# A change to a kernel

A Trainium2 kernel in raw Bass. Each change is traced through the code before it is run; then its result is given, and at the end why.

## The kernel

This version passes the check below. Parts that the changes do not touch are left out, as marked.

~~~python
from contextlib import ExitStack
import concourse.bass as bass
# ... lines 3 to 8 stand in the diff
ACT = mybir.ActivationFunctionType
AX_X = mybir.AxisListType.X
P = 128
EPS = 1e-5
MASKED = -1e10
TOP_K = 2
ROW = 2
def flamingo_gated_layer(nc, x, ctx_in, mask, g_xattn, g_ffn, Wq, bq, Wk, bk, Wv, bv, Wfc, bfc,
                         gate_kernel, w0, w1, wo, out):
    B, S, D = x.shape
    K2 = ctx_in.shape[1]
    HD = 16
    H = D // HD
    QT = S // P
    NT = B * QT
    DC = D // P
    E, _, F = w0.shape
    FC = F // P
    scale = float(HD) ** -0.5
# ... lines 28 to 35 left out
    HK = H * K2
    CH = -(-HK // P)
    first_head = [min(P * c // K2, H - 3) for c in range(CH)]
    VW = HD + 1
    T_GROUPS = [(0, 4), (4, 8), (8, CH)]
    REGION = NT + 1
    MOE_T = NT * TOP_K + E
    SPARE = MOE_T - NT * TOP_K + 1
    RW = D + ROW
    routed = nc.dram_tensor("routed_rows", [(E * REGION + SPARE) * P, RW], F32, kind="Internal").ap()
# ... lines 46 to 68 stand in the diff
        masked = sb("masked", [P, B * K2], BF16)
        own_i = sb("own_i", [P, HC], I32)
# ... lines 71 to 76 stand in the diff
        head_of = sb("head_of", [P, CH, 3])
        token_id = sb("token_id", [P, NT])
        token_i = sb("token_i", [P, NT], I32)
        expert_i = sb("expert_i", [P, 2, E], I32)
# ... lines 81 to 83 left out
        pad_rows = sb("pad_rows", [P, RW])
        pad_i = sb("pad_i", [P, 1], I32)
        xb = sb("xb", [P, 2, QT, D])
        xg = sb("xg", [P, 2, QT, D])
# ... lines 88 to 94 stand in the diff
        mrow = sb("mrow", [P, 2, K2], BF16)
        vbd = sb("vbd", [P, 2, CH, 3, VW])
        prob = sb("prob", [P, 2, CH * P])
        probT = sb("probT", [P, CH, P])
        mx = sb("mx", [P, 2, H])
        rden = sb("rden", [P, H])
        on = sb("on", [P, D])
# ... lines 102 to 136 left out
        tile_i = sb("tile_i", [P, MOE_T], I32)
        tile_f = sb("tile_f", [P, MOE_T])
        past = sb("past", [P, MOE_T, E])
# ... lines 140 to 157 stand in the diff
        psG = ps("psG", [P, 512])
# ... lines 159 to 164 stand in the diff
        wT_ps, wT_sb, tanh_done, valid_done = sem("wT_ps"), sem("wT_sb"), sem("tanh_done"), sem("valid_done")
        stat1, mvar1, eps1, rstd1, xn_done = sem("stat1"), sem("mvar1"), sem("eps1"), sem("rstd1"), sem("xn_done")
# ... lines 167 to 172 stand in the diff
        stat2, mvar2, eps2, rstd2, xn2_done = sem("stat2"), sem("mvar2"), sem("eps2"), sem("rstd2"), sem("xn2_done")
        n2T_ps, n2T_sb, g_ps, r_ps = sem("n2T_ps"), sem("n2T_sb"), sem("g_ps"), sem("r_ps")
        l_cp, l_max, l_idx, l_idf, l_oh, l_any, gap_done = (
            sem(n) for n in ("l_cp", "l_max", "l_idx", "l_idf", "l_oh", "l_any", "gap_done"))
        egap_done, w_sum, w_rec, w_one, w_done = (sem(n) for n in ("egap_done", "w_sum", "w_rec", "w_one", "w_done"))
        pos_done, base_done, pick_done, slotf_done, slot_done = (
            sem(n) for n in ("pos_done", "base_done", "pick_done", "slotf_done", "slot_done"))
# ... lines 180 to 188 stand in the diff
        LOOPS = B // UNR
        PEELED = 2
        def batches(eng, body):
            for b in range(PEELED * UNR):
                body(b, b % UNR, b // UNR)
            with eng.Fori(PEELED, LOOPS - 1) as it:
# ... lines 195 to 198 left out
        def tiles(eng, body, n=MOE_T, unroll=4):
            for u in range(unroll):
                body(u, u, 0)
            with eng.Fori(1, n // unroll - 1) as it:
                for u in range(unroll):
                    body(it * unroll + u, u, it)
            for u in range(unroll):
                body(n - unroll + u, u, n // unroll - 1)
        def known(v, least):
            return not isinstance(v, int) or v >= least
        def below(v, end):
            return not isinstance(v, int) or v < end
        def after(eng, *waits):
            for done, v in waits:
                eng.wait_ge(done, v)
            if waits:
                eng.sem_inc(passed[eng.engine], 1)
        block = ctx.enter_context(nc.Block())
        @block.sync
        def _(sp):
            def load_batch(b, u):
                sp.dma_start(xb[:, u], x_t[b] if isinstance(b, int) else x_t[bass.ds(b, 1)].rearrange("o p t d -> p (o t) d")).then_inc(x_in[u], 16)
                sp.dma_start(cb[:, u], ctx_in[b] if isinstance(b, int) else ctx_in[bass.ds(b, 1)].rearrange("o k d -> k (o d)")).then_inc(ctx_in_s[u], 16)
            sp.dma_start(xb[:, 0], x_t[0]).then_inc(x_in[0], 16)
            sp.dma_start(cb[:, 0], ctx_in[0]).then_inc(ctx_in_s[0], 16)
            for n, w in enumerate((Wk, Wq, Wv, Wfc)):
                sp.dma_start(raw[:, n], w.rearrange("(c p) d -> p c d", p=P)).then_inc(raw_in, 16)
            load_batch(1, 1)
            sp.dma_start(mask_sb, mask.rearrange("b k -> (b k)").rearrange("(o n) -> o n", o=1).to_broadcast([P, B * K2])).then_inc(mask_in, 16)
# ... lines 228 to 237 stand in the diff
                sp.dma_start(dst, x1[:, slot_]).then_inc(x1_out[slot_], 16)
            def batch(b, u, n):
                if known(b, 1):
                    store_x1(b * QT - 1, 1)
                if below(b, B - 2):
                    after(sp, (xn_done, b + 1))
                    after(sp, (xg_done, QT * (b + 1)))
# ... lines 245 to 250 stand in the diff
            for done in scattered:
                sp.wait_ge(done, 32 * NT // 4)
            for e in range(E):
                r = sp.value_load(base_i[0:1, e:e + 1], min_val=e * REGION * P, max_val=e * REGION * P + NT * P)
                sp.dma_start(routed[bass.ds(r, P), :], pad_rows[:]).then_inc(pad_out, 16)
            for s in range(SPARE):
                t0 = (E * REGION + s) * P
                sp.dma_start(routed[t0:t0 + P, :], pad_rows[:]).then_inc(pad_out, 16)
# ... lines 259 to 270 stand in the diff
            gp.dma_start(gates[:, 1:2], gf.to_broadcast([P, 1])).then_inc(gates_in, 16)
            gp.dma_start(bfc_rows[:], bfc.rearrange("(o d) -> o d", o=1).to_broadcast([P, D])).then_inc(const_in, 16)
            with nc.allow_non_contiguous_dma(reason="biases, one word a partition"):
                for n, v in enumerate((bq, bk, bv)):
                    for a in range(DC):
                        gp.dma_start(bias[:, n, a:a + 1], v[a * P:(a + 1) * P].rearrange("(q o) -> q o", o=1)).then_inc(const_in, 16)
            gp.iota(head_i[:], [[P, CH], [-K2, H]], base=0, channel_multiplier=1).then_inc(iota_done, 1)
            gp.iota(own_i[:], [[-HD, HC]], base=0, channel_multiplier=1).then_inc(iota_done, 1)
            gp.iota(token_i[:], [[P, NT]], base=0, channel_multiplier=1).then_inc(iota_done, 1)
            gp.iota(expert_i[:], [[0, 2], [1, E]], base=0, channel_multiplier=0).then_inc(iota_done, 1)
            gp.iota(tile_i[:], [[1, MOE_T]], base=0, channel_multiplier=0).then_inc(iota_done, 1)
            gp.iota(pad_i[:], [[0, 1]], base=NT * P, channel_multiplier=1).then_inc(iota_done, 1)
            gp.memset(ident[:], 0.0).then_inc(iota_done, 1)
            gp.memset(upper[:], 1.0).then_inc(iota_done, 1)
            gp.wait_ge(iota_done, N_IOTA)
            gp.affine_select(out=ident[:], in_=ident[:], compare_op=ALU.not_equal, fill=1.0, base=0,
                             pattern=[[-1, P]], channel_multiplier=1).then_inc(ident_done, 1)
            gp.affine_select(out=upper[:], in_=upper[:], compare_op=ALU.is_gt, fill=0.0, base=0,
                             pattern=[[1, P]], channel_multiplier=-1).then_inc(ident_done, 1)
            def rstd_1(b):
                after(gp, (mvar1, QT * (b + 1)))
                gp.tensor_scalar(ve1[:], mv1[:, :, 1], EPS, 1.0, ALU.add, ALU.mult).then_inc(eps1, 1)
                gp.wait_ge(eps1, b + 1)
                gp.tensor_tensor(rs1[:], ve1[:], half_neg[:], ALU.pow).then_inc(rstd1, 1)
            def spread_keys(b, u):
                after(gp, *([(s_ps, QT * (b - 1))] if known(b, 2) else []))
                gp.tensor_copy(mrow[0:1, u], masked[0:1, bass.ds(b * K2, K2)]).then_inc(mrow_done, 1)
                gp.wait_ge(k_sb, DC * (b + 1))
                for c in range(DC):
                    gp.tensor_tensor(kbd[:, u, c], kT[:, c].rearrange("p (o k) -> p o k", o=1).to_broadcast([P, HC, K2]),
                                     own[:].rearrange("p (h o) -> p h o", o=1).to_broadcast([P, HC, K2]), ALU.mult).then_inc(kbd_done, 1)
            def residual(b, u, n):
# ... lines 303 to 305 left out
                for t in range(QT):
                    gp.tensor_tensor(xg[:, u, t], xb[:, u, t], bfc_rows[:], ALU.add).then_inc(xg_done, 1)
# ... lines 308 to 313 left out
            def rstd_2(i):
                after(gp, (mvar2, i + 1))
                gp.tensor_scalar(ve2[:], mv2[:, 1:2], EPS, 1.0, ALU.add, ALU.mult).then_inc(eps2, 1)
                gp.wait_ge(eps2, i + 1)
                gp.tensor_tensor(rs2[:], ve2[:], half_neg[:, 0:1], ALU.pow).then_inc(rstd2, 1)
            def number_rows(i, u4):
                after(gp, (xn2_done, i + 1))
                gp.tensor_copy(rows[:, u4, :, D], token_id[:, bass.ds(i, 1)].to_broadcast([P, TOP_K])).then_inc(row_id, 1)
            def scatter(i, u4):
                after(gp, (slot_done, i + 1), (w_done, i + 1), (row_copy, i + 1), (row_id, i + 1))
                for k in range(TOP_K):
                    gp.indirect_dma_start(out=routed, out_offset=bass.IndirectOffsetOnAxis(ap=slot[:, u4, k:k + 1], axis=0),
                                          in_=rows[:, u4, k, :], in_offset=None).then_inc(scattered[u4], 16)
            def batch(b, u, n):
                for t in range(QT):
                    i = b * QT + t
                    u4 = u * QT + t
# ... lines 331 to 338 left out
                    if known(i, 3):
                        scatter(i - 3, (u4 - 3) % 4)
                    if t == 1 and below(b, B - 2):
                        spread_keys(b + 2, u)
            batches(gp, batch)
            rstd_2(NT - 1)
# ... lines 345 to 357 stand in the diff
        def _(act):
            act.wait_ge(gates_in, 32)
            act.activation(tanhg[:], gates[:], ACT.Tanh).then_inc(tanh_done, 1)
            for n, name in enumerate(("wk", "wq", "wv", "wfc")):
                act.wait_ge(wT_ps, n + 1)
                act.copy(wT[name][:].rearrange("p c d -> p (c d)"), banks4[:, n]).then_inc(wT_sb, 1)
            act.wait_ge(const_in, 16 * CONST_LOADS)
            def ctx_evac(b):
# ... lines 366 to 374 stand in the diff
            def q_evac(b, u):
                act.wait_ge(q_ps, b + 1)
                for a in range(DC):
                    act.activation(qT[:, u, a], psA[:, a * S:(a + 1) * S], ACT.Identity, bias=bias[:, 0, a:a + 1]).then_inc(q_sb, 1)
            def t_evac(i, g):
# ... lines 380 to 383 left out
                act.copy(probT[:, c0:c1].rearrange("p c q -> p (c q)"), psT[:, 0:(c1 - c0) * P]).then_inc(t_sb, 1)
            def exp_scores(i, t):
                act.wait_ge(s_sub, 2 * (i + 1))
                act.activation(prob[:, t, 0:HK], prob[:, t, 0:HK], ACT.Exp, scale=scale).then_inc(p_done, 1)
            def n2_evac(i):
                act.wait_ge(n2T_ps, i + 1)
                act.copy(xn2T[:].rearrange("p c q -> p (c q)"), psG[:, 0:D]).then_inc(n2T_sb, 1)
            def exp_gap(i):
                act.wait_ge(gap_done, i + 1)
                act.activation(egap[:], gap[:], ACT.Exp).then_inc(egap_done, 1)
            def o_evac(i):
# ... lines 395 to 406 stand in the diff
                for t in range(QT):
                    i = b * QT + t
                    u4 = u * QT + t
                    if known(i, 1):
                        o_evac(i - 1)
                    t_evac(i, 0)
# ... lines 413 to 420 stand in the diff
                    if t == 0 and below(b, B - 1):
                        q_evac(b + 1, 1 - u)
                    if t == 1 and below(b, B - 2):
                        ctx_evac(b + 2)
                    if t == 0 or below(b, B - 1):
# ... lines 426 to 431 stand in the diff
            exp_gap(NT - 2)
            copy_row(NT - 1, 3)
            n2_evac(NT - 1)
# ... lines 435 to 459 stand in the diff
            dve.memset(pad_rows[:, 0:D], 0.0).then_inc(dv_const, 1)
            dve.memset(pad_rows[:, D + 1:D + 2], 0.0).then_inc(valid_done, 1)
            dve.memset(half_neg[:], -0.5).then_inc(valid_done, 1)
            dve.memset(ones[:], 1.0).then_inc(valid_done, 1)
            dve.memset(one_e[:], 1.0).then_inc(valid_done, 1)
            dve.wait_ge(iota_done, N_IOTA)
            dve.tensor_copy(pad_rows[:, D:D + 1], pad_i[:]).then_inc(valid_done, 1)
            dve.tensor_copy(token_id[:], token_i[:]).then_inc(valid_done, 1)
            dve.tensor_copy(expert_f[:], expert_i[:]).then_inc(valid_done, 1)
            dve.tensor_copy(tile_f[:], tile_i[:]).then_inc(valid_done, 1)
            dve.tensor_copy(head_f[:], head_i[:]).then_inc(valid_done, 1)
            dve.tensor_copy(own_f[:], own_i[:]).then_inc(valid_done, 1)
            dve.wait_ge(valid_done, 10)
            dve.tensor_scalar(head_lt[:], head_f[:], K2 - 0.5, None, ALU.is_lt).then_inc(valid_done, 1)
            dve.tensor_scalar(own_lt[:], own_f[:], HD - 0.5, None, ALU.is_lt).then_inc(valid_done, 1)
            dve.tensor_scalar(region0[:], expert_f[:, 0], float(REGION * P), None, ALU.mult).then_inc(valid_done, 1)
            dve.tensor_scalar(base[:], expert_f[:, 0], float(REGION * P), None, ALU.mult).then_inc(valid_done, 1)
            dve.wait_ge(valid_done, 14)
            dve.scalar_tensor_tensor(out=own[:], in0=own_f[:], scalar=-0.5, in1=own_lt[:], op0=ALU.is_gt, op1=ALU.mult).then_inc(valid_done, 1)
            dve.scalar_tensor_tensor(out=head_f[:], in0=head_f[:], scalar=-0.5, in1=head_lt[:], op0=ALU.is_gt, op1=ALU.mult).then_inc(valid_done, 1)
            dve.wait_ge(valid_done, 16)
            for c in range(CH):
                dve.tensor_copy(head_of[:, c], head_f[:, c, first_head[c]:first_head[c] + 3]).then_inc(valid_done, 1)
            dve.wait_ge(valid_done, 16 + CH)
            for u in range(2):
                dve.tensor_copy(vbd[:, u, :, :, HD], head_of[:]).then_inc(valid_done, 1)
            dve.wait_ge(mask_in, 16)
            dve.tensor_scalar(valid[:], mask_sb, 0, None, ALU.not_equal).then_inc(valid_done, 1)
            dve.tensor_scalar(masked[:], mask_sb, 0, MASKED / scale, ALU.is_equal, ALU.mult).then_inc(valid_done, 1)
            dve.wait_ge(const_in, 16 * CONST_LOADS)
            dve.wait_ge(tanh_done, 1)
# ... lines 491 to 497 stand in the diff
                if known(b, 1):
                    dve.wait_ge(rstd1, b)
                for t in range(QT):
                    dve.bn_stats(st1[:, t], xb[:, u, t]).then_inc(stat1, 1)
                after(dve, (stat1, QT * (b + 1)))
                for t in range(QT):
                    dve.bn_aggr(mv1[:, t], st1[:, t]).then_inc(mvar1, 1)
            def norm_1(b, u):
# ... lines 506 to 509 left out
                for t in range(QT):
                    m = dve.tensor_scalar(xn[:, t], xb[:, u, t], mv1[:, t, 0:1], rs1[:, t:t + 1], ALU.subtract, ALU.mult)
                m.then_inc(xn_done, 1)
            def k_evac(b):
                dve.wait_ge(k_ps, b + 1)
                if known(b, 1):
                    dve.wait_ge(kbd_done, DC * b)
# ... lines 517 to 522 stand in the diff
                                  psA[:, 0:CH * 3 * HD].rearrange("p (n d) -> p n d", d=HD),
                                  head_of[:].rearrange("p c (h o) -> p (c h) o", o=1).to_broadcast([P, CH * 3, HD]), ALU.mult).then_inc(v_sb, 1)
            def softmax_shift(i, t):
# ... lines 526 to 532 left out
                for sv, h0, n, k in parts:
                    dve.tensor_tensor(prob[:, t, h0 * K2:(h0 + n * k) * K2].rearrange("p (n h k) -> p n h k", n=n, k=K2), sv,
                                      mx[:, t, h0:h0 + n * k].rearrange("p (n h o) -> p n h o", n=n, o=1).to_broadcast([P, n, k, K2]),
                                      ALU.subtract).then_inc(s_sub, 1)
            def o_norm(i):
                dve.wait_ge(o_ps, i + 1)
                ov = psB[:, 0:H * VW].rearrange("p (h d) -> p h d", d=VW)
                dve.reciprocal(rden[:], ov[:, :, HD]).then_inc(o_rec, 1)
                dve.wait_ge(o_rec, i + 1)
                dve.tensor_tensor(on[:].rearrange("p (h d) -> p h d", d=HD), ov[:, :, 0:HD],
                                  rden[:].rearrange("p (h o) -> p h o", o=1).to_broadcast([P, H, HD]), ALU.mult).then_inc(o_sb, 1)
            def residual_1(i, u, t, b):
# ... lines 545 to 548 left out
                dve.scalar_tensor_tensor(out=x1[:, t], in0=psB[:, 0:D], scalar=tanhg[:, 0:1], in1=xg[:, u, t], op0=ALU.mult, op1=ALU.add).then_inc(x1_done, 1)
# ... lines 550 to 553 left out
            def norm_2(i, t, u4, n):
                dve.wait_ge(rstd2, i + 1)
                dve.wait_ge(mvar2, i + 1)
                if known(n, 1):
                    dve.wait_ge(scattered[u4], 32 * n)
                dve.tensor_scalar(rows[:, u4, 0, 0:D], x1[:, t], mv2[:, 0:1], rs2[:, 0:1], ALU.subtract, ALU.mult).then_inc(xn2_done, 1)
            def choose(i):
                dve.wait_ge(g_ps, i + 1)
                dve.tensor_copy(logit[:], psG[:, D:D + E]).then_inc(l_cp, 1)
# ... lines 563 to 568 left out
                dve.tensor_tensor(gap[:], top[:, 1:2], top[:, 0:1], ALU.subtract).then_inc(gap_done, 1)
# ... lines 570 to 572 left out
                dve.tensor_tensor(chosen[:], expert_f[:], topf[:].rearrange("p (k o) -> p k o", o=1).to_broadcast([P, TOP_K, E]), ALU.is_equal).then_inc(l_oh, 1)
                dve.wait_ge(l_oh, i + 1)
                dve.tensor_tensor(chosen_any[:], chosen[:, 0], chosen[:, 1], ALU.add).then_inc(l_any, 1)
            def place(i, u4):
                dve.wait_ge(r_ps, i + 1)
                dve.tensor_tensor(pos[:], psG[:, D + E:D + 2 * E], base[:], ALU.add).then_inc(pos_done, 1)
                dve.wait_ge(egap_done, i + 1)
                dve.tensor_scalar(wsum[:], egap[:], 1.0, None, ALU.add).then_inc(w_sum, 1)
                dve.wait_ge(pos_done, i + 1)
                dve.tensor_tensor(base[:], psG[:, D + 2 * E:D + 3 * E], base[:], ALU.add).then_inc(base_done, 1)
                dve.tensor_tensor(picked[:], chosen[:], pos[:].rearrange("p (o e) -> p o e", o=1).to_broadcast([P, TOP_K, E]), ALU.mult).then_inc(pick_done, 1)
# ... lines 584 to 586 left out
                dve.tensor_reduce(slotf[:], picked[:], AX_X, ALU.add).then_inc(slotf_done, 1)
                dve.wait_ge(w_rec, i + 1)
                dve.tensor_tensor(rows[:, u4, 0, D + 1:D + 2], wrec[:], tanhg[:, 1:2], ALU.mult).then_inc(w_one, 1)
                dve.wait_ge(slotf_done, i + 1)
                dve.tensor_copy(slot[:, u4], slotf[:]).then_inc(slot_done, 1)
# ... lines 592 to 602 stand in the diff
            def batch(b, u, n):
                for t in range(QT):
                    i = b * QT + t
                    u4 = u * QT + t
                    if t == 0 or below(b, B - 1):
                        softmax_shift(i + 1, 1 - t)
                    if known(i, 1):
                        residual_1(i - 1, u if t else 1 - u, 1 - t, b if t else b - 1)
# ... lines 611 to 627 stand in the diff
            norm_2(NT - 1, 1, 3, LOOPS - 1)
            place(NT - 2, 2)
            choose(NT - 1)
            place(NT - 1, 3)
            steps = [0]
            def step(m):
                m.then_inc(tab, 1)
                steps[0] += 1
                dve.wait_ge(tab, steps[0])
# ... lines 637 to 649 left out
            step(dve.tensor_tensor(past[:], past[:], skip[:].rearrange("p (o e) -> p o e", o=1).to_broadcast([P, MOE_T, E]), ALU.mult))
            step(dve.tensor_reduce(tblk[:], past[:], AX_X, ALU.add))
            step(dve.tensor_tensor(tblk[:], tblk[:], tile_f[:], ALU.add))
            step(dve.tensor_copy(tblk_i[:], tblk[:]))
            dve.engine_nop().then_inc(tab_done, 1)
# ... lines 655 to 678 stand in the diff
            pe.wait_ge(raw_in, 16 * 4)
            for n in range(4):
                for c in range(DC):
                    for o in range(DC):
                        m = pe.transpose(banks4[:, n, (c * DC + o) * P:(c * DC + o + 1) * P], raw[:, n, o, c * P:(c + 1) * P], ident[:])
                m.then_inc(wT_ps, 1)
            def ctx_T(b, u, n):
                pe.wait_ge(ctx_in_s[u], 16 * (n + 1))
                if known(b, 1):
                    pe.wait_ge(k_sb, DC * b)
                for c in range(DC):
# ... lines 690 to 699 stand in the diff
                if known(b, 1):
                    pe.wait_ge(v_sb, b)
                for c in range(DC):
                    for t in range(QT):
                        m = pe.transpose(psA[:, c * S + t * P:c * S + (t + 1) * P], xn[:, t, c * P:(c + 1) * P], ident[:])
                m.then_inc(xT_ps, 1)
            def queries(b):
                pe.wait_ge(xT_sb, b + 1)
                for a in range(2):
# ... lines 709 to 726 stand in the diff
                pe.wait_ge(mrow_done, b + 1)
                if known(i, 1):
                    pe.wait_ge(s_sub, 2 * i)
                for n, h, k in S_BANKS:
                    pe.matmul(psS[:, n, 0:k * K2], ones[0:1, :], mrow[0:1, u].rearrange("p (o k) -> p o k", o=1).to_broadcast([1, k, K2]),
# ... lines 732 to 779 left out
            def rank(i):
                pe.wait_ge(l_any, i + 1)
                pe.matmul(psG[:, D + E:D + 2 * E], upper[:], chosen_any[:], start=True, stop=True)
                pe.matmul(psG[:, D + 2 * E:D + 3 * E], ones[:], chosen_any[:], start=True, stop=True).then_inc(r_ps, 1)
            pe.wait_ge(wT_sb, 4)
            pe.wait_ge(dv_const, 2)
            pe.wait_ge(gate_in, 16)
            ctx_T(0, 0, 0)
# ... lines 788 to 795 stand in the diff
            scores(1, 0, 1, 0)
            def batch(b, u, n):
                more = below(b, B - 1)
                for t in range(QT):
                    i = b * QT + t
                    u4 = u * QT + t
# ... lines 802 to 804 left out
                    if known(i, 2):
                        n2_T(i - 2, (u4 - 2) % 4)
                    if known(i, 1):
# ... lines 808 to 819 stand in the diff
                    if known(i, 2):
                        rank(i - 2)
                    if t == 1 and below(b, B - 2):
# ... lines 823 to 829 left out
            gate(NT - 2)
            rank(NT - 2)
# ... lines 832 to 880 stand in the diff
            g_T(MOE_T - 1, 3)
            down(MOE_T - 1, 3, expert_of(MOE_T - 1))
# ... lines 883 to 886 left out
def kernel(**inputs):
# ... lines 888 to 897 left out
    B, S, D = inputs["x"].shape
# ... lines 899 to 902 left out
~~~

## The check

Each version is built for the chip and then run in the instruction-level simulator with its race detector on. The run must end, and the outputs must be finite and agree with the reference within bounds. A version can fail by a data race, a semaphore race, a deadlock, NaN or inf, wrong values, a read of memory that it has not written, or a refusal by the build. The simulator fills memory that was never written with NaN and refuses most reads of bytes that still belong to an earlier tile. The race detector takes semaphore waits and drains, with what follows from them, as order. Queue order serves between TensorE's matmuls and transposes, except in the row-tile case below; on another engine it does not order a compute instruction's write after an earlier compute instruction's read, whatever the distance. It also counts as data races, when nothing orders them, two engines on one PSUM bank and 32-partition quadrant, reads included; two matmuls from different row tiles of one tiling mode into one bank and quadrant; and two Pool instructions in which different Q7 cores both read or both write the same 16 partitions, the cores being counted from each operand's start partition. A wait on an engine's compute instruction covers its earlier compute instructions. Most reads of SBUF or PSUM bytes last written under another tensor's name are refused, padding included.

## Change 1, to the kernel above

~~~diff
--- before.py
+++ after.py
@@ -3,6 +3,7 @@
 from concourse import mybir
 F32 = mybir.dt.float32
 BF16 = mybir.dt.bfloat16
+F32R = mybir.dt.float32r
 I32 = mybir.dt.int32
 U32 = mybir.dt.uint32
 ALU = mybir.AluOpType
@@ -46,23 +47,38 @@
     x_t = x.rearrange("b (t p) d -> b p t d", p=P)
     gx = g_xattn.rearrange("(o a) -> o a", o=1)
     gf = g_ffn.rearrange("(o a) -> o a", o=1)
-    with ExitStack() as ctx:
+    NQ = E * DC
+    QW = 2 * F + FC // DC * D
+    FR = QW // F
+    assert FR == 3 and FC // DC * D == F and NQ == B // 2
+    EARLY = 2 * DC
+    split_w = nc.dram_tensor("split_weights", [NQ, P, 2 * QW], F32, kind="Internal").ap()
+    with ExitStack() as ctx, ExitStack() as attention:
+        memory = ctx
         def sb(name, shape, dt=F32):
-            return ctx.enter_context(nc.sbuf_tensor(name, shape, dt))
+            return memory.enter_context(nc.sbuf_tensor(name, shape, dt))
         def ps(name, shape, dt=F32):
             return ctx.enter_context(nc.psum_tensor(name, shape, dt))
         def sem(name):
             return ctx.enter_context(nc.semaphore(name))
-        w0_sb = sb("w0_sb", [P, E, DC, F])
-        w1_sb = sb("w1_sb", [P, E, DC, F])
-        wo_sb = sb("wo_sb", [P, E, FC, D])
+        ident = sb("ident", [P, P])
+        texp_i = sb("texp_i", [P, MOE_T], I32)
+        tblk_i = sb("tblk_i", [P, MOE_T], I32)
+        et = sb("et", [P, 4, RW])
+        hs = sb("hs", [P, F])
+        eid = sb("eid", [P, 4], I32)
+        etT = sb("etT", [P, 2, 2, DC, P], F32R)
+        hgT = sb("hgT", [P, 2, FC, P], F32R)
+        memory = attention
+        sb("early_weights", [P, EARLY * 2 * QW])
+        w_raw = sb("w_raw", [P, FR, F])
+        w_part = sb("w_part", [P, 2, FR, F], F32R)
         wT = {n: sb(f"{n}T", [P, DC, D]) for n in ("wq", "wk", "wv", "wfc")}
         gate_sb = sb("gate_sb", [P, DC, E])
         bias = sb("bias", [P, 3, DC])
         bfc_rows = sb("bfc_rows", [P, D])
         gates = sb("gates", [P, 2])
         tanhg = sb("tanhg", [P, 2])
-        ident = sb("ident", [P, P])
         upper = sb("upper", [P, P], BF16)
         ones = sb("ones", [P, P], BF16)
         valid = sb("valid", [P, B * K2], BF16)
@@ -71,6 +87,7 @@
         own_f = sb("own_f", [P, HC])
         own_lt = sb("own_lt", [P, HC])
         own = sb("own", [P, HC])
+        pick_key = sb("pick_key", [K2, 3 * K2], BF16)
         head_i = sb("head_i", [P, CH, H], I32)
         head_f = sb("head_f", [P, CH, H])
         head_lt = sb("head_lt", [P, CH, H])
@@ -88,7 +105,9 @@
         cb = sb("cb", [K2, 2, D])
         xn = sb("xn", [P, QT, D])
         xnT = sb("xnT", [P, DC, S])
-        ctxT = sb("ctxT", [P, DC, 3, K2])
+        ctxT = sb("ctxT", [P, DC, K2])
+        vparts = sb("vparts", [K2, 3, D], BF16)
+        vrest = sb("vrest", [K2, D])
         qT = sb("qT", [P, 2, 2, S])
         kT = sb("kT", [P, DC, K2])
         kbd = sb("kbd", [P, 2, DC, HC, K2])
@@ -140,18 +159,11 @@
         texp = sb("texp", [P, MOE_T])
         texp2 = sb("texp2", [P, MOE_T])
         tblk = sb("tblk", [P, MOE_T])
-        texp_i = sb("texp_i", [P, MOE_T], I32)
-        tblk_i = sb("tblk_i", [P, MOE_T], I32)
+        raw = sb("raw", [P, 4, DC, D])
         mask_sb = prob[:].rearrange("p t n -> p (t n)").bitcast(I32)[:, 0:B * K2]
-        et = sb("et", [P, 4, RW])
-        hbuf = sb("hbuf", [P, 4, F])
-        hs, hg = hbuf[:, 0:2], hbuf[:, 2:4]
-        raw = hbuf[:].rearrange("p n (c d) -> p n c d", c=DC)
-        kbd_flat = kbd[:].rearrange("p u c h k -> p (u c h k)")
-        hgT = kbd_flat[:, 0:2 * F].rearrange("p (u c q) -> p u c q", u=2, c=FC)
-        etT = kbd_flat[:, 2 * F:2 * F + 2 * D].rearrange("p (u c q) -> p u c q", u=2, c=DC)
-        ey = sb("ey", [P, 2, D])
-        eid = sb("eid", [P, 4], I32)
+        attention.close()
+        memory = ctx
+        w_all = sb("w_all", [P, NQ, 2, FR, F], F32R)
         banks4 = ps("banks4", [P, 4, 512])
         psS, psK = banks4[:, 0:3], banks4[:, 3]
         psT = ps("psT", [P, 512])
@@ -159,6 +171,7 @@
         psA = ps("psA", [P, 512])
         psB = ps("psB", [P, 512])
         raw_in, const_in, mask_in, gates_in = sem("raw_in"), sem("const_in"), sem("mask_in"), sem("gates_in")
+        raw_w, w_lo, w_hi, split_out, w_in = sem("raw_w"), sem("w_lo"), sem("w_hi"), sem("split_out"), sem("w_in")
         gate_in, moe_in, x_in, ctx_in_s = sem("gate_in"), sem("moe_in"), [sem("x_in0"), sem("x_in1")], [sem("ctx_in0"), sem("ctx_in1")]
         x1_out, pad_out, scattered = [sem("x1_out0"), sem("x1_out1")], sem("pad_out"), [sem(f"scattered{j}") for j in range(4)]
         iota_done, ident_done, dv_const, sel_done = sem("iota_done"), sem("ident_done"), sem("dv_const"), sem("sel_done")
@@ -167,6 +180,7 @@
         xg_done, kbd_done, mrow_done = sem("xg_done"), sem("kbd_done"), sem("mrow_done")
         ctxT_ps, ctxT_sb, xT_ps, xT_sb = sem("ctxT_ps"), sem("ctxT_sb"), sem("xT_ps"), sem("xT_sb")
         k_ps, k_sb, q_ps, q_sb, v_ps, v_sb = (sem(n) for n in ("k_ps", "k_sb", "q_ps", "q_sb", "v_ps", "v_sb"))
+        v_nat, v_part, v_rest = sem("v_nat"), sem("v_part"), sem("v_rest")
         s_ps, s_max, s_sub, p_done = sem("s_ps"), sem("s_max"), sem("s_sub"), sem("p_done")
         t_ps, t_sb, o_ps, o_rec, o_sb = sem("t_ps"), sem("t_sb"), sem("o_ps"), sem("o_rec"), sem("o_sb")
         oT_ps, oT_sb, y_ps, x1_done = sem("oT_ps"), sem("oT_sb"), sem("y_ps"), sem("x1_done")
@@ -180,9 +194,9 @@
         row_copy, row_id = sem("row_copy"), sem("row_id")
         passed = {e.engine: sem(f"passed{n}") for n, e in enumerate((nc.sync, nc.gpsimd, nc.vector))}
         tab, tab_done = sem("tab"), sem("tab_done")
-        et_in, etT_ps, etT_sb, h0_ps, h1_ps = [sem(f"et_in{j}") for j in range(4)], sem("etT_ps"), sem("etT_sb"), sem("h0_ps"), sem("h1_ps")
-        hs_done, hg_done, hgT_ps, hgT_sb, ey_ps, ey_done, eid_done, added = (
-            sem(n) for n in ("hs_done", "hg_done", "hgT_ps", "hgT_sb", "ey_ps", "ey_done", "eid_done", "added"))
+        et_in, etT_ps, etT_hi, etT_lo, h0_ps, h1_ps = [sem(f"et_in{j}") for j in range(4)], sem("etT_ps"), sem("etT_hi"), sem("etT_lo"), sem("h0_ps"), sem("h1_ps")
+        hs_done, hg_done, hgT_ps, hgT_hi, hgT_lo, ey_ps, ey_done, eid_done, added = (
+            sem(n) for n in ("hs_done", "hg_done", "hgT_ps", "hgT_hi", "hgT_lo", "ey_ps", "ey_done", "eid_done", "added"))
         CONST_LOADS = 1 + 3 * 2
         N_IOTA, N_SEL = 8, 3
         UNR = 2
@@ -228,10 +242,22 @@
             sp.dma_start(gate_sb[:], gate_kernel.rearrange("(c p) e -> p c e", p=P)).then_inc(gate_in, 16)
             sp.wait_ge(dv_const, 1)
             sp.dma_start(out[NT * P:NT * P + P, :], pad_rows[:, 0:D]).then_inc(pad_out, 16)
-            for e in range(E):
-                sp.dma_start(w0_sb[:, e], w0[e].rearrange("(c p) f -> p c f", p=P)).then_inc(moe_in, 16)
-                sp.dma_start(w1_sb[:, e], w1[e].rearrange("(c p) f -> p c f", p=P)).then_inc(moe_in, 16)
-                sp.dma_start(wo_sb[:, e], wo[e].rearrange("(c p) d -> p c d", p=P)).then_inc(moe_in, 16)
+            def load_piece(q):
+                for n, w in enumerate((w0, w1)):
+                    rows_ = w.rearrange("e k f -> (e k) f")
+                    sp.dma_start(w_raw[:, n], rows_[bass.ds(q * P, P), :]).then_inc(raw_w, 16)
+                rows_ = wo.rearrange("e k d -> (e k) d")
+                src = rows_[bass.ds(q * 2 * P, 2 * P), :].rearrange("(o p) d -> p o d", o=2)
+                sp.dma_start(w_raw[:, 2].rearrange("p (o d) -> p o d", o=2), src).then_inc(raw_w, 16)
+            def store_piece(q):
+                sp.wait_ge(w_lo, FR * (q + 1))
+                dst = split_w[q] if isinstance(q, int) else split_w[bass.ds(q, 1)].rearrange("o p n -> p (o n)")
+                sp.dma_start(dst, w_part[:].rearrange("p s r f -> p (s r f)").bitcast(F32)).then_inc(split_out, 16)
+            def fetch_piece(q):
+                if q:
+                    sp.wait_ge(w_in, 16 * q)
+                sp.dma_start(w_all[:, q].rearrange("p s r f -> p (s r f)").bitcast(F32), split_w[q]).then_inc(w_in, 16)
+            load_piece(0)
             def store_x1(i, slot_):
                 sp.wait_ge(x1_done, i + 1)
                 dst = out[i * P:(i + 1) * P, :] if isinstance(i, int) else out[bass.ds(i * P, P), :]
@@ -245,6 +271,14 @@
                     after(sp, (ctxT_ps, b + 1))
                     load_batch(b + 2, u)
                 store_x1(b * QT, 0)
+                if not below(b, B - UNR):
+                    sp.wait_ge(split_out, 16 * (LOOPS - 1))
+                    for q in range(u * DC, (u + 1) * DC):
+                        fetch_piece(q)
+                if u == 1:
+                    store_piece(n)
+                    if below(b, B - 1):
+                        load_piece(n + 1)
             batches(sp, batch)
             store_x1(NT - 1, 1)
             sp.wait_ge(tab_done, 1)
@@ -259,12 +293,9 @@
             sp.wait_ge(pad_out, 16 * (1 + E + SPARE))
             for done in x1_out:
                 sp.wait_ge(done, 16 * B)
-            def load_rows(t, u, q):
-                if known(t, 4):
-                    after(sp, (ey_done, t - 3), (eid_done, t - 3))
-                r = sp.value_load(tblk_i[0:1, bass.ds(t, 1)], min_val=0, max_val=E * REGION + SPARE - 1)
-                sp.dma_start(et[:, u], routed[bass.ds(r * P, P), :]).then_inc(et_in[u], 16)
-            tiles(sp, load_rows)
+            sp.wait_ge(split_out, 16 * NQ)
+            for q in range(EARLY, NQ):
+                fetch_piece(q)
         @block.gpsimd
         def _(gp):
             gp.dma_start(gates[:, 0:1], gx.to_broadcast([P, 1])).then_inc(gates_in, 16)
@@ -345,13 +376,22 @@
             number_rows(NT - 1, 3)
             for i in range(NT - 3, NT):
                 scatter(i, i % 4)
+            def load_rows(t, u):
+                r = gp.value_load(tblk_i[0:1, bass.ds(t, 1)], min_val=0, max_val=E * REGION + SPARE - 1)
+                gp.dma_start(et[:, u], routed[bass.ds(r * P, P), :]).then_inc(et_in[u], 16)
             def add_rows(t, u, q):
-                after(gp, (ey_done, t + 1), (eid_done, t + 1), *([(added, 16 * t)] if known(t, 1) else []))
+                after(gp, (ey_done, t + 1), (eid_done, t + 1))
                 gp.indirect_dma_start(out=out, out_offset=bass.IndirectOffsetOnAxis(ap=eid[:, u:u + 1], axis=0),
-                                      in_=ey[:, u % 2, :], in_offset=None, compute_op=ALU.add).then_inc(added, 16)
+                                      in_=et[:, u, 0:D], in_offset=None, compute_op=ALU.add).then_inc(added, 16)
+                if below(t, MOE_T - 3) and known(t, 1):
+                    after(gp, (added, 16 * t))
+                    load_rows(t + 3, (u + 3) % 4)
+            gp.wait_ge(tab_done, 1)
             for done in x1_out:
                 gp.wait_ge(done, 16 * B)
             gp.wait_ge(pad_out, 16 * (1 + E + SPARE))
+            for u in range(4):
+                load_rows(u, u)
             tiles(gp, add_rows)
             gp.wait_ge(added, 16 * MOE_T)
         @block.scalar
@@ -366,9 +406,7 @@
                 act.wait_ge(ctxT_ps, b + 1)
                 if known(b, 1):
                     act.wait_ge(v_ps, b)
-                for c in range(DC):
-                    src = psK[:, c * K2:(c + 1) * K2].rearrange("p (o k) -> p o k", o=1).to_broadcast([P, 3, K2])
-                    act.copy(ctxT[:, c], src).then_inc(ctxT_sb, 1)
+                act.copy(ctxT[:].rearrange("p c k -> p (c k)"), psK[:, 0:DC * K2]).then_inc(ctxT_sb, 1)
             def x_evac(b):
                 act.wait_ge(xT_ps, b + 1)
                 act.copy(xnT[:].rearrange("p c s -> p (c s)"), psA[:]).then_inc(xT_sb, 1)
@@ -395,12 +433,21 @@
                 act.wait_ge(oT_ps, i + 1)
                 for c in range(DC):
                     act.activation(onT[:, c], psB[:, c * P:(c + 1) * P], ACT.Identity, bias=bias[:, 2, c:c + 1]).then_inc(oT_sb, 1)
+            def split_high(q, r):
+                act.wait_ge(raw_w, 16 * 3 * (q + 1))
+                if known(q, 1):
+                    act.wait_ge(split_out, 16 * q)
+                act.copy(w_part[:, 0, r], w_raw[:, r]).then_inc(w_hi, 1)
             def copy_row(i, u4):
                 act.wait_ge(xn2_done, i + 1)
                 act.copy(rows[:, u4, 1, 0:D], rows[:, u4, 0, 0:D]).then_inc(row_copy, 1)
+            def v_first(b):
+                act.wait_ge(v_nat, b + 1)
+                act.copy(vparts[:, 0], psA[0:K2, 0:D]).then_inc(v_part, 1)
             ctx_evac(0)
             x_evac(0)
             q_evac(0, 0)
+            v_first(0)
             ctx_evac(1)
             exp_scores(0, 0)
             def batch(b, u, n):
@@ -413,8 +460,8 @@
                     if known(i, 2):
                         n2_evac(i - 2)
                     t_evac(i, 1)
-                    if t == 0 and below(b, B - 1):
-                        x_evac(b + 1)
+                    if below(b, B - 1):
+                        x_evac(b + 1) if t == 0 else v_first(b + 1)
                     t_evac(i, 2)
                     if known(i, 2):
                         exp_gap(i - 2)
@@ -426,6 +473,8 @@
                         exp_scores(i + 1, 1 - t)
                     if known(i, 1):
                         copy_row(i - 1, (u4 - 1) % 4)
+                    if u4 < FR:
+                        split_high(n, u4)
             batches(act, batch)
             o_evac(NT - 1)
             n2_evac(NT - 2)
@@ -435,25 +484,31 @@
             exp_gap(NT - 1)
             def e_evac(t, u):
                 act.wait_ge(etT_ps, t + 1)
-                act.copy(etT[:, u % 2].rearrange("p c q -> p (c q)"), psG[:, 0:D]).then_inc(etT_sb, 1)
+                act.copy(etT[:, u % 2, 0].rearrange("p c q -> p (c q)"), psG[:, 0:D]).then_inc(etT_hi, 1)
             def silu(t, u):
                 act.wait_ge(h0_ps, t + 1)
-                if known(t, 2):
-                    act.wait_ge(hg_done, t - 1)
-                act.activation(hs[:, u % 2], banks4[:, u % 2], ACT.Silu).then_inc(hs_done, 1)
+                if known(t, 1):
+                    act.wait_ge(hgT_ps, t)
+                act.activation(hs[:], banks4[:, u % 2], ACT.Silu).then_inc(hs_done, 1)
+            def g_evac(t):
+                act.wait_ge(hgT_ps, t + 1)
+                if known(t, 1):
+                    act.wait_ge(ey_ps, t)
+                act.copy(hgT[:, 0].rearrange("p c q -> p (c q)"), psT[:]).then_inc(hgT_hi, 1)
             def y_evac(t, u):
                 act.wait_ge(ey_ps, t + 1)
-                if known(t, 2):
-                    act.wait_ge(added, 16 * (t - 1))
-                act.activation(ey[:, u % 2], psB[:, 0:D], ACT.Copy, scale=et[:, u, D + 1:D + 2]).then_inc(ey_done, 1)
+                act.activation(et[:, u, 0:D], psB[:, 0:D], ACT.Copy, scale=et[:, u, D + 1:D + 2]).then_inc(ey_done, 1)
             e_evac(0, 0)
             def tile(t, u, q):
+                silu(t, u)
+                if known(t, 1):
+                    g_evac(t - 1)
                 if below(t, MOE_T - 1):
                     e_evac(t + 1, u + 1)
-                silu(t, u)
                 if known(t, 1):
                     y_evac(t - 1, (u - 1) % 4)
             tiles(act, tile)
+            g_evac(MOE_T - 1)
             y_evac(MOE_T - 1, 3)
         @block.vector
         def _(dve):
@@ -491,7 +546,9 @@
             dve.tensor_scalar(bfc_rows[:], bfc_rows[:], tanhg[:, 0:1], None, ALU.mult).then_inc(valid_done, 1)
             dve.wait_ge(valid_done, 21 + CH)
             dve.memset(prob[:, :, HK:CH * P], 0.0).then_inc(valid_done, 1)
-            dve.wait_ge(valid_done, 22 + CH)
+            dve.wait_ge(ident_done, 2)
+            dve.tensor_copy(pick_key[:].rearrange("p (o k) -> p o k", o=3), ident[0:K2, 0:K2].rearrange("p (o k) -> p o k", o=1).to_broadcast([K2, 3, K2])).then_inc(valid_done, 1)
+            dve.wait_ge(valid_done, 23 + CH)
             dve.engine_nop().then_inc(dv_const, 1)
             def stats_1(b, u, n):
                 dve.wait_ge(x_in[u], 16 * (n + 1))
@@ -517,6 +574,13 @@
                 for a in range(DC):
                     dve.scalar_tensor_tensor(out=kT[:, a], in0=psK[:, a * K2:(a + 1) * K2], scalar=bias[:, 1, a:a + 1],
                                              in1=valid[:, bass.ds(b * K2, K2)], op0=ALU.add, op1=ALU.mult).then_inc(k_sb, 1)
+            def v_split(b):
+                dve.wait_ge(v_part, 3 * b + 1)
+                dve.tensor_tensor(vrest[:], psA[0:K2, 0:D], vparts[:, 0], ALU.subtract).then_inc(v_rest, 1)
+                dve.wait_ge(v_rest, b + 1)
+                dve.tensor_copy(vparts[:, 1], vrest[:]).then_inc(v_part, 1)
+                dve.wait_ge(v_part, 3 * b + 2)
+                dve.tensor_tensor(vparts[:, 2], vrest[:], vparts[:, 1], ALU.subtract).then_inc(v_part, 1)
             def v_evac(b, u):
                 dve.wait_ge(v_ps, b + 1)
                 dve.tensor_tensor(vbd[:, u, :, :, 0:HD].rearrange("p c h d -> p (c h) d"),
@@ -592,11 +656,15 @@
                 dve.wait_ge(w_one, i + 1)
                 dve.tensor_tensor(rows[:, u4, 1, D + 1:D + 2], rows[:, u4, 0, D + 1:D + 2], egap[:], ALU.mult).then_inc(w_done, 1)
                 dve.wait_ge(base_done, i + 1)
+            def split_low(q, r):
+                dve.wait_ge(w_hi, FR * q + r + 1)
+                dve.tensor_tensor(w_part[:, 1, r], w_raw[:, r], w_part[:, 0, r].bitcast(F32), ALU.subtract).then_inc(w_lo, 1)
             stats_1(0, 0, 0)
             norm_1(0, 0)
             stats_1(1, 1, 0)
             k_evac(0)
             norm_1(1, 1)
+            v_split(0)
             v_evac(0, 0)
             k_evac(1)
             softmax_shift(0, 0)
@@ -611,17 +679,21 @@
                     if known(i, 2):
                         choose(i - 2)
                     if t == 1 and below(b, B - 1):
-                        v_evac(b + 1, 1 - u)
+                        v_split(b + 1)
                     if t == 1 and below(b, B - 2):
                         stats_1(b + 2, u, n + 1)
                     if known(i, 1):
                         norm_2(i - 1, 1 - t, (u4 - 1) % 4, n if u4 else n - 1)
+                    if t == 1 and below(b, B - 1):
+                        v_evac(b + 1, 1 - u)
                     o_norm(i)
                     if known(i, 2):
                         place(i - 2, (u4 - 2) % 4)
                     if t == 1 and below(b, B - 2):
                         k_evac(b + 2)
                         norm_1(b + 2, u)
+                    if u4 < FR:
+                        split_low(n, u4)
             batches(dve, batch)
             residual_1(NT - 1, 1, 1, B - 1)
             choose(NT - 2)
@@ -655,24 +727,28 @@
             def glu(t, u):
                 dve.wait_ge(h1_ps, t + 1)
                 dve.wait_ge(hs_done, t + 1)
-                if known(t, 2):
-                    dve.wait_ge(hgT_ps, t - 1)
-                dve.tensor_tensor(hg[:, u % 2], banks4[:, 2 + u % 2], hs[:, u % 2], ALU.mult).then_inc(hg_done, 1)
-            def g_evac(t, u):
-                dve.wait_ge(hgT_ps, t + 1)
-                if known(t, 2):
-                    dve.wait_ge(ey_ps, t - 1)
-                dve.tensor_copy(hgT[:, u % 2].rearrange("p c q -> p (c q)"), psT[:]).then_inc(hgT_sb, 1)
+                dve.tensor_tensor(hs[:], banks4[:, 2 + u % 2], hs[:], ALU.mult).then_inc(hg_done, 1)
+            def g_low(t):
+                dve.wait_ge(hgT_hi, t + 1)
+                dve.tensor_tensor(hgT[:, 1].rearrange("p c q -> p (c q)"), psT[:], hgT[:, 0].rearrange("p c q -> p (c q)").bitcast(F32),
+                                  ALU.subtract).then_inc(hgT_lo, 1)
+            def e_low(t, u):
+                dve.wait_ge(etT_hi, t + 1)
+                dve.tensor_tensor(etT[:, u % 2, 1].rearrange("p c q -> p (c q)"), psG[:, 0:D],
+                                  etT[:, u % 2, 0].rearrange("p c q -> p (c q)").bitcast(F32), ALU.subtract).then_inc(etT_lo, 1)
+            e_low(0, 0)
             def tile(t, u, q):
+                if known(t, 1):
+                    g_low(t - 1)
                 dve.wait_ge(et_in[u], 16 * (q + 1))
                 if known(t, 4):
                     dve.wait_ge(added, 16 * (t - 3))
                 dve.tensor_copy(eid[:, u:u + 1], et[:, u, D:D + 1]).then_inc(eid_done, 1)
-                if known(t, 1):
-                    g_evac(t - 1, (u - 1) % 4)
+                if below(t, MOE_T - 1):
+                    e_low(t + 1, u + 1)
                 glu(t, u)
             tiles(dve, tile)
-            g_evac(MOE_T - 1, 3)
+            g_low(MOE_T - 1)
         @block.tensor
         def _(pe):
             pe.wait_ge(ident_done, 2)
@@ -690,10 +766,10 @@
                     m = pe.transpose(psK[:, c * K2:(c + 1) * K2], cb[:, u, c * P:(c + 1) * P], ident[0:K2, 0:K2])
                 m.then_inc(ctxT_ps, 1)
             def keys(b):
-                pe.wait_ge(ctxT_sb, DC * (b + 1))
+                pe.wait_ge(ctxT_sb, b + 1)
                 for a in range(2):
                     for c in range(DC):
-                        m = pe.matmul(psK[:, a * K2:(a + 1) * K2], wT["wk"][:, c, a * P:(a + 1) * P], ctxT[:, c, 0], start=(c == 0), stop=(c == DC - 1))
+                        m = pe.matmul(psK[:, a * K2:(a + 1) * K2], wT["wk"][:, c, a * P:(a + 1) * P], ctxT[:, c], start=(c == 0), stop=(c == DC - 1))
                 m.then_inc(k_ps, 1)
             def x_T(b):
                 pe.wait_ge(xn_done, b + 1)
@@ -709,18 +785,19 @@
                     for c in range(DC):
                         m = pe.matmul(psA[:, a * S:(a + 1) * S], wT["wq"][:, c, a * P:(a + 1) * P], xnT[:, c], start=(c == 0), stop=(c == DC - 1))
                 m.then_inc(q_ps, 1)
-            def values(b, part):
-                if part == 0:
-                    pe.wait_ge(q_sb, DC * (b + 1))
-                half = CH // 2
-                for j in range(half * part, half * part + half if part == 0 else CH):
+            def values(b):
+                pe.wait_ge(q_sb, DC * (b + 1))
+                for c in range(DC):
+                    m = pe.matmul(psA[0:K2, 0:D], ctxT[:, c], wT["wv"][:, c], start=(c == 0), stop=(c == DC - 1))
+                m.then_inc(v_nat, 1)
+            def flatten_values(b):
+                pe.wait_ge(v_part, 3 * (b + 1))
+                for j in range(CH):
                     s = P * j % K2
                     h = first_head[j]
-                    for c in range(DC):
-                        lhsT = ctxT[:, c].rearrange("p o k -> p (o k)")[:, s:s + P]
-                        m = pe.matmul(psA[:, j * 3 * HD:(j + 1) * 3 * HD], lhsT, wT["wv"][:, c, h * HD:(h + 3) * HD], start=(c == 0), stop=(c == DC - 1))
-                if part == 1:
-                    m.then_inc(v_ps, 1)
+                    for n in range(3):
+                        m = pe.matmul(psA[:, j * 3 * HD:(j + 1) * 3 * HD], pick_key[:, s:s + P], vparts[:, n, h * HD:(h + 3) * HD], start=(n == 0), stop=(n == 2))
+                m.then_inc(v_ps, 1)
             def scores(i, u, t, b):
                 pe.wait_ge(q_sb, DC * (b + 1))
                 pe.wait_ge(kbd_done, DC * (b + 1))
@@ -788,8 +865,8 @@
             x_T(0)
             keys(0)
             queries(0)
-            values(0, 0)
-            values(0, 1)
+            values(0)
+            flatten_values(0)
             ctx_T(1, 1, 0)
             scores(0, 0, 0, 0)
             keys(1)
@@ -808,12 +885,12 @@
                         project(i - 1)
                     prob_T(i, t, 1)
                     if more:
-                        x_T(b + 1) if t == 0 else values(b + 1, 0)
+                        x_T(b + 1) if t == 0 else values(b + 1)
                     if known(i, 2):
                         gate(i - 2)
                     prob_T(i, t, 2)
                     if more:
-                        queries(b + 1) if t == 0 else values(b + 1, 1)
+                        queries(b + 1) if t == 0 else flatten_values(b + 1)
                     if t == 1 and below(b, B - 2):
                         ctx_T(b + 2, u, n + 1)
                     attend(i, u, b)
@@ -832,49 +909,55 @@
             n2_T(NT - 1, 3)
             gate(NT - 1)
             rank(NT - 1)
-            pe.wait_ge(moe_in, 16 * 3 * E)
             pe.wait_ge(tab_done, 1)
+            PARTS = ((0, 0), (0, 1), (1, 0))
             def e_T(t, u, q):
                 pe.wait_ge(et_in[u], 16 * (q + 1))
                 if known(t, 1):
-                    pe.wait_ge(etT_sb, t)
+                    pe.wait_ge(etT_lo, t)
                 for c in range(DC):
                     m = pe.transpose(psG[:, c * P:(c + 1) * P], et[:, u, c * P:(c + 1) * P], ident[:])
                 m.then_inc(etT_ps, 1)
-            def up(t, u, e, w, bank, done):
-                for c in range(DC):
-                    m = pe.matmul(banks4[:, bank], etT[:, u % 2, c], w[:].rearrange("p e c f -> p (e c) f")[:, bass.ds(e * DC + c, 1), :].rearrange("p o f -> p (o f)"),
-                                  start=(c == 0), stop=(c == DC - 1))
+            w_runs = w_all[:].rearrange("p q s r f -> p (q s r) f")
+            def weight(e, c, part, run):
+                return w_runs[:, bass.ds(((e * DC + c) * 2 + part) * FR + run, 1), :].rearrange("p o f -> p (o f)")
+            def up(t, u, e, n, bank, done):
+                steps = [(a, w, c) for a, w in PARTS for c in range(DC)]
+                for j, (a, w, c) in enumerate(steps):
+                    m = pe.matmul(banks4[:, bank], etT[:, u % 2, a, c], weight(e, c, w, n), start=(j == 0), stop=(j == len(steps) - 1))
                 m.then_inc(done, 1)
             def g_T(t, u):
                 pe.wait_ge(hg_done, t + 1)
                 if known(t, 1):
-                    pe.wait_ge(hgT_sb, t)
+                    pe.wait_ge(hgT_lo, t)
                 for c in range(FC):
-                    m = pe.transpose(psT[:, c * P:(c + 1) * P], hg[:, u % 2, c * P:(c + 1) * P], ident[:])
+                    m = pe.transpose(psT[:, c * P:(c + 1) * P], hs[:, c * P:(c + 1) * P], ident[:])
                 m.then_inc(hgT_ps, 1)
             def down(t, u, e):
-                pe.wait_ge(hgT_sb, t + 1)
+                pe.wait_ge(hgT_hi, t + 1)
                 if known(t, 1):
                     pe.wait_ge(ey_done, t)
-                for c in range(FC):
-                    m = pe.matmul(psB[:, 0:D], hgT[:, u % 2, c], wo_sb[:].rearrange("p e c d -> p (e c) d")[:, bass.ds(e * FC + c, 1), :].rearrange("p o d -> p (o d)"),
-                                  start=(c == 0), stop=(c == FC - 1))
+                steps = [(a, w, c) for a, w in PARTS for c in range(FC)]
+                for j, (a, w, c) in enumerate(steps):
+                    if (a, c) == (1, 0):
+                        pe.wait_ge(hgT_lo, t + 1)
+                    m = pe.matmul(psB[:, 0:D], hgT[:, a, c], weight(e, c // 2, w, 2)[:, c % 2 * D:(c % 2 + 1) * D], start=(j == 0), stop=(j == len(steps) - 1))
                 m.then_inc(ey_ps, 1)
             def expert_of(t):
                 return pe.value_load(texp_i[0:1, bass.ds(t, 1)], min_val=0, max_val=E - 1)
             e_T(0, 0, 0)
             def tile(t, u, q):
                 e = expert_of(t)
-                pe.wait_ge(etT_sb, t + 1)
+                pe.wait_ge(w_in, (e + 1) * (DC * 16))
+                pe.wait_ge(etT_lo, t + 1)
                 if known(t, 2):
                     pe.wait_ge(hg_done, t - 1)
-                up(t, u, e, w0_sb, u % 2, h0_ps)
+                up(t, u, e, 0, u % 2, h0_ps)
                 if known(t, 1):
                     g_T(t - 1, (u - 1) % 4)
                 if below(t, MOE_T - 1):
                     e_T(t + 1, (u + 1) % 4, q + (u == 3))
-                up(t, u, e, w1_sb, 2 + u % 2, h1_ps)
+                up(t, u, e, 1, 2 + u % 2, h1_ps)
                 if known(t, 1):
                     down(t - 1, (u - 1) % 4, expert_of(t - 1))
             tiles(pe, tile)
~~~

### Trace

1. Hunks in order.
- F32R dtype added.
- Pools split: `ident`, `texp_i`, `tblk_i`, `et`, `hs`, `eid`, `etT`, `hgT` persist. The rest goes on `attention`, which is closed before `w_all` is made.
- `pick_key`, `vparts`, `vrest` are new and `ctxT` shrinks. `hbuf`, `ey` and the aliases go.
- New semaphores: `raw_w`, `w_lo`, `w_hi`, `split_out`, `w_in`, `v_nat`, `v_part`, `v_rest`, `etT_hi/lo`, `hgT_hi/lo`.
- SP: `load_piece`, `store_piece`, `fetch_piece`; `load_rows` leaves SP.
- Pool: `load_rows` arrives, and `add_rows` loses its leading wait on `added`.
- ACT, DVE and PE: weight split, value split, and a three-product F32R expert phase.

2. Overlay. `w_all` begins where `early_weights` began. A piece is 2·3·F words, and `EARLY` is 4 pieces, so pieces 0–3 lie in bytes that no attention tensor uses. Does a later piece overwrite live attention bytes? SP fetches 4 onward after `scattered`, `tab_done`, `pad_out`, `x1_out` and `split_out`. Final row writers feed the scatters, rank feeds `place`, and the table work precedes `tab_done`. `base_i` is read by SP itself before the pad DMAs it then waits for. Closed by those waits. The shapes of E and B are not printed, so the space total cannot be formed exactly. If F=512, D=256, E=8, B=32, then `w_all` is 196608 bytes and the persistent tiles are 512+544+544+4128+2048+16+4096+4096 = 15984, in all 212592 against about 212,800. That fits.

3. Split pipeline. Piece n: three loads give `raw_w` 48(n+1); `split_high` runs at u4=0,1,2 and waits for it; `split_low` waits `w_hi` 3n+r+1; `store_piece(n)` waits `w_lo` 3(n+1), then `load_piece(n+1)` is issued. At n=1 ACT waits `split_out` 16 before rewriting `w_part`, and DVE follows ACT through `w_hi`. At the last batch no load follows, and NQ = B//2 stores are made. At b=B-2, LOOPS-1 stores are already issued and the wait is 16(LOOPS-1), so no deadlock. `fetch_piece` serializes on `w_in`, so PE's `w_in` wait at (e+1)·DC·16 cannot be met by a mixture.

4. Weight index: ((e·DC+c)·2+part)·3+run matches the layout q, s, r. Run 2 holds two blocks of `wo`, and `c // 2` with `c % 2 * D` picks block 2c'+o. Correct. F32R operands are written by ACT and DVE as F32R, and DMA copies go through F32 views of the same bytes. The Trainium skill does not say more on rounding; no fault shows.

5. Values. `values` waits `q_sb`, then writes `psA[0:K2, 0:D]`; ACT takes `vparts[:, 0]` after `v_nat`; DVE makes the other two at `v_part` 3b+1 and 3b+2. `flatten_values` waits 3(b+1), so both PSUM readers are finished before `psA` is overwritten. ACT's next increment needs `v_nat` b+2, which follows the flattening on PE, so the shared `v_part` is ordered. `pick_key` adds one to `valid_done`, and the wait becomes 23+CH. Consistent.

6. Expert buffers. `hs` is one buffer: `silu(t)` waits `hgT_ps` t, after the transposes of t-1. `e_evac(t+1)` comes after `silu(t)`, whose `h0_ps` wait covers both `up` calls of t-1, so the etT slot is free. `hgT` is guarded by `ey_ps` t, `psT` by `hgT_lo`, `psG` by `etT_lo`. ACT and DVE reads of one bank are chained by `hgT_hi` and `etT_hi`. No cycle was found: the load for t+1 is issued at trip t-2, needing only `ey_done` t-1.

7. Row loads on Pool. Does `routed` hold its rows when Pool reads it? Pool waits `pad_out` at 16(1+E+SPARE), and SP issues the pad DMAs after its `scattered` waits. Closed.

8. `add_rows`. The old line began with `(added, 16 * t)` in the waits before the DMA, so one accumulate was in flight at a time. The new line is `after(gp, (ey_done, t + 1), (eid_done, t + 1))`. Trip 0 issues add 0 and waits for nothing on `added`. Trip 1 issues add 1, also `.then_inc(added, 16)`, and then runs `after(gp, (added, 16 * t))` with value 16. Does anything order add 0's completion before add 1's issue? `ey_done` 2 comes from `y_evac(1)`, and `eid_done` 2 from DVE, whose wait on `added` starts at t=4. Neither follows add 0. So two DMAs are in flight on one semaphore, and the wait at 16 can be met by increments of either. The Trainium skill's DMA page states exactly this: the later DMA's early engine completions can fill the count, and one queue does not order two DMAs.

9. What the wait protects: `load_rows(4, 0)` overwrites `et[:, 0]`, the source of add 0, so the ambiguity is not idle. A middle trip t=20 is alike: add 20 is issued, then 320 is awaited with add 19 possibly unfinished. DVE's `added` wait at 16(t-3) inherits the same uncertainty. The last three trips issue adds with no wait between them.

10. A second consequence: accumulates t and t+1 into `out` may overlap. Within one expert the tokens differ, but at an expert boundary a token can be in both, and pad rows in different tiles name the same rows from NT·P. The skill says that an accumulate beside another access to the same bytes can lose a write. The old leading wait prevented this; it would be a data race on DRAM.

11. Ranking. The ambiguous wait on `added` arises at trip 1, from instructions that nothing orders, whatever the routing. The overlap in `out` depends on the indices and comes later for ordinary routing; the conflict on `et` follows from the same ambiguous wait. The forecast is a semaphore race on `added`, with a data race as the nearest alternative.

Verdict before the run: it fails with a semaphore race (chance of passing: 13 in 100).

### Result

The version failed with a semaphore race.

~~~text
SemaphoreRace: Pool (I-1017) waits for semaphore $214 added >= 16, which can be met by Pool (I-1009) (incremented it to 16) and also by Pool (I-1015) (incremented it to 32): on hardware the wait may pass after either.
~~~

## Trying a fix

Step 8 found this: the wait for `added >= 16` is trip 1's `after(gp, (added, 16 * t))`, met by add 0 (I-1009, to 16) or add 1 (I-1015, to 32). The leading wait must return before each accumulate, which also closes step 10's overlap; the later duplicate can go.

~~~diff
--- before.py
+++ after.py
@@ -381,9 +381,8 @@
                 gp.dma_start(et[:, u], routed[bass.ds(r * P, P), :]).then_inc(et_in[u], 16)
             def add_rows(t, u, q):
-                after(gp, (ey_done, t + 1), (eid_done, t + 1))
+                after(gp, (ey_done, t + 1), (eid_done, t + 1), *([(added, 16 * t)] if known(t, 1) else []))
                 gp.indirect_dma_start(out=out, out_offset=bass.IndirectOffsetOnAxis(ap=eid[:, u:u + 1], axis=0),
                                       in_=et[:, u, 0:D], in_offset=None, compute_op=ALU.add).then_inc(added, 16)
                 if below(t, MOE_T - 3) and known(t, 1):
-                    after(gp, (added, 16 * t))
                     load_rows(t + 3, (u + 3) % 4)
             gp.wait_ge(tab_done, 1)
~~~

Add t is now issued only after adds 0 to t-1 have landed, so every wait on `added`, on Pool and DVE, has one way to be met. The load for t+3 reuses the slot of add t-1, already covered. No cycle appears, since add t-1 needs nothing from add t. Space is unchanged. The remaining risk is a hidden fault in the overlay or the split products, which the race may have masked. Chance of passing: 84 in 100.

The patched version passed the check.

The pass confirms the cause: with the wait on `added` before each add from trip 1 on, no race is left for the check to report, and no fault hidden in the overlay or the split products showed. The patched version was not run on a chip. The patch cures the fault. It gives up only the overlap of two accumulates; the early reload and the split weights stay. The dropped later wait was redundant, as the leading one has the same threshold.

## Why change 1 failed

Where a wait counts a DMA's increment, an increment that it did not count is safe only when it is ordered after the wait or after the increments that the wait counted; add 1's was ordered after neither. The message names the two increments that can meet the wait, and the Trainium skill's DMA page describes how two DMAs in flight on one semaphore can fill a count together. Before the change, the leading wait on `added` protected these lines.

A chip could be harmed (not run): by that page, the reload of `et[:, 0]` could overtake add 0's read where the two run on different DMA engines, and overlapping accumulates on shared rows of `out` could lose additions.

The trace in hindsight. The forecast was right; step 8 decides it, and its wait value 16 matches the message; the step does not name 32. Small false words:
- Step 6, "needing only `ey_done` t-1": the load issued at trip t-2 also needs `eid_done` t-1 and `added` 16(t-2).
- Step 8, "The old line began with `(added, 16 * t)`": it stood last of three waits, though before the DMA.
- Step 9, "no wait between them": the last three trips keep the `ey_done` and `eid_done` waits; only the direct wait on `added` is missing.

Step 2's total rests on assumed shapes; its sum recounts to 212592, and the patched version's pass settles that the space suffices. Step 10's overlap on `out` was not reported; the patched version's leading wait removes it.

To carry over. When a wait on a DMA semaphore moves from before a DMA to after it, check whether that DMA increments the same semaphore: the earlier threshold can then be met by a mixture of both transfers, unless that DMA is ordered after the increments that the wait counts.
